# A change to a kernel

A Trainium2 kernel in raw Bass. Each change is traced through the code before it is run; then its result is given, and at the end why.

## The inputs

From the reference program:

~~~python
kernel_name = 'mk_adaln_d2_jaxref_r8_ba14d4'
~~~

The reference program's inputs, by name, type and shape:

~~~text
L0_attn_x: float32 [32, 256, 128]
L0_attn_Wq: float32 [128, 128]
L0_attn_Wk: float32 [128, 128]
L0_attn_Wv: float32 [128, 128]
L0_attn_Wo: float32 [128, 128]
L0_attn_ln_g: float32 [128]
L0_attn_ln_b: float32 [128]
L0_attn_head_scales: float32 [8]
L0_attn_head_dirs: float32 [8, 3]
L0_ffn_gate_w: bfloat16 [32, 128]
L0_ffn_bias: float32 [32]
L0_ffn_W1: bfloat16 [32, 128, 64]
L0_ffn_W3: bfloat16 [32, 128, 64]
L0_ffn_W2: bfloat16 [32, 64, 128]
L0_ffn_sw1: bfloat16 [64, 128]
L0_ffn_sw3: bfloat16 [64, 128]
L0_ffn_sw2: bfloat16 [128, 64]
L0_c: float32 [32, 128]
L0_wmod: float32 [128, 768]
L1_attn_Wk: float32 [128, 128]
L1_attn_bk: float32 [128]
L1_attn_Wq: float32 [128, 128]
L1_attn_bq: float32 [128]
L1_attn_Wv: float32 [128, 128]
L1_attn_bv: float32 [128]
L1_attn_Wbeta: float32 [16, 128]
L1_attn_bbeta: float32 [16]
L1_attn_conv_k: float32 [128, 4]
L1_attn_conv_q: float32 [128, 4]
L1_attn_conv_v: float32 [128, 4]
L1_attn_rms_w: float32 [8]
L1_attn_Wout: float32 [128, 128]
L1_attn_bout: float32 [128]
L1_ffn_norm_scale: float32 [128]
L1_ffn_w_router: float32 [8, 128]
L1_ffn_w_up: float32 [8, 704, 128]
L1_ffn_w_down: float32 [8, 128, 352]
L1_c: float32 [32, 128]
L1_wmod: float32 [128, 768]
~~~

## The kernel

This version passes the check below. Parts that the changes do not touch are left out, as marked.

~~~python
from contextlib import ExitStack
import numpy as np
import concourse.bass as bass
from concourse import mybir
F32 = mybir.dt.float32
BF16 = mybir.dt.bfloat16
U32 = mybir.dt.uint32
ALU = mybir.AluOpType
ACT = mybir.ActivationFunctionType
AX = mybir.AxisListType
B, T, D = 32, 256, 128
N = B * T
LN_EPS = 1e-5
RMS_EPS = 1e-6
CH = 512
NCH = N // CH
BPC = CH // T
H0, DH0 = 8, 16
GROUPS, PER = 2, 4
SLOT = 32
KB = T // SLOT
# ... lines 22 to 25 left out
H1, DH1, CONV = 16, 8, 4
# ... lines 27 to 85 left out
class Scope(ExitStack):
# ... lines 87 to 89 left out
    def sb(self, name, shape, dt=F32):
        return self.enter_context(self.nc.sbuf_tensor(f"{self.name}_{name}", shape, dt))
    def ps(self, name, shape=(128, 512), dt=F32):
        return self.enter_context(self.nc.psum_tensor(f"{self.name}_{name}", list(shape), dt))
    def sems(self, names, tag=""):
        made = {n: self.nc.alloc_semaphore(f"{self.name}_{n}{tag}") for n in names.split()}
        self.taken += made.values()
        return Named(made)
# ... lines 98 to 181 left out
PAR = 2
def load_phase(nc, dram, g):
    SIDE = PAR * TILES
    LAST = NCH // PAR - 1
    ROOT = Rstd.STEPS
    with Scope(nc, "load") as s:
        rows = s.sb("rows", [128, 4, PAR, TILES, D])
        unit = s.sb("unit", [128, PAR, TILES, D])
# ... lines 190 to 206 left out
        cols = lambda i, par: bass.ds(i * (PAR * CH) + par * CH, CH)
        both = range(PAR)
# ... lines 209 to 230 left out
                        last = nc.tensor.transpose(x_ps[par][:, 128 * r:128 * r + 128], rows[:, i % 4, par, r, :], g.t("ident"))
                    last.then_inc(k[par].x_turned, 1)
            def channels(i):
                for par in both:
                    pe.wait_ge(k[par].unit, i + 1)
                    if i > 0:
                        pe.wait_ge(k[par].modulated, i)
                    for r in range(TILES):
                        last = nc.tensor.transpose(channel[par][:, 128 * r:128 * r + 128], unit[:, par, r, :], g.t("ident"))
                    last.then_inc(k[par].by_channel, 1)
# ... lines 241 to 255 left out
                        last = nc.tensor.transpose(channel2[par][:, 128 * r:128 * r + 128], unit2[:, par, r, :], g.t("ident"))
# ... lines 257 to 386 left out
def attention_phase(nc, dram, g):
    with Scope(nc, "attn") as s:
# ... lines 389 to 411 left out
        PITCH = T + SLOT
        turned = s.sb("turned", [128, 2, GROUPS, KB * PITCH])
# ... lines 414 to 751 left out
        self.eng, self.sem, self.per, self.it, self.n = eng, sem, per, it, 0
    def __call__(self, ins, wait=True):
# ... lines 754 to 760 left out
TILES = CH // 128
ROW = D + E0
def route_phase(nc, dram, g):
    SIDE = PAR * TILES
    CHOICES = SIDE * K0
    LAST = NCH // PAR - 1
# ... lines 767 to 769 left out
    with Scope(nc, "route") as s:
        gate_w = s.sb("gate_w", [128, E0], BF16)
        gate_wf = s.sb("gate_wf", [128, E0])
        bias = s.sb("bias", [128, E0])
        iota = s.sb("iota", [128, CAP], BF16)
        before = s.sb("before", [128, 128], BF16)
# ... lines 776 to 779 left out
        unit = s.sb("unit", [128, PAR * CH])
# ... lines 781 to 785 left out
        rows = s.sb("rows", [128, 2, SIDE, ROW])
# ... lines 787 to 861 left out
                    last = nc.tensor.transpose(var[:, 128 * j:128 * j + 128], g.xnT[:, tile(i, j)], g.t("ident"))
# ... lines 863 to 906 left out
            def modulate(i):
                act.wait_ge(c.unit, i + 1)
                for j in range(PAR * BPC):
                    b = i * (PAR * BPC) + j
                    last = nc.scalar.activation(g.xnT[:, bass.ds(b * T, T)], unit[:, j * T:(j + 1) * T], ACT.Identity,
                                                scale=g.mod[:, 0, 4, bass.ds(b, 1)], bias=g.mod[:, 0, 3, bass.ds(b, 1)])
                last.then_inc(c.modulated, 1)
# ... lines 914 to 969 left out
        def _(dve):
# ... lines 971 to 974 left out
            nc.vector.tensor_copy(before[:, :], g.t("before")).then_inc(c.consts, 1)
# ... lines 976 to 980 left out
            def norm(i):
# ... lines 982 to 1073 left out
def experts_phase(nc, dram, g):
    LAST = E0 // PAR - 1
    AHEAD = 8
    with Scope(nc, "exp") as s:
# ... lines 1078 to 1085 left out
        rows = s.sb("rows", [128, E0 * ROW])
# ... lines 1087 to 1092 left out
        turned = s.ps("turned")
# ... lines 1094 to 1126 left out
        def _(pe):
            def turn(i):
                pe.wait_ge(gathered[i], 16 * PAR)
                pe.wait_ge(c.x_copied, i)
                for par in range(PAR):
                    e = i * PAR + par
                    last = nc.tensor.transpose(turned[:, par * 128:(par + 1) * 128], rows[:, e * ROW:e * ROW + D], g.t("ident"))
                last.then_inc(c.turned, 1)
# ... lines 1135 to 1173 left out
        def _(act):
            def copy_x(i):
                act.wait_ge(c.turned, i + 1)
                act.wait_ge(c.up, i)
                nc.scalar.activation(xgT[:, :, :].rearrange("p n t -> p (n t)"), turned[:, 0:PAR * 128], ACT.Copy).then_inc(c.x_copied, 1)
# ... lines 1179 to 1187 left out
            act.wait_ge(c.w_in, 64)
            nc.scalar.activation(sw2[:, :], sw2_bf[:, :], ACT.Copy).then_inc(c.sw_ready, 1)
            nc.scalar.activation(w2[:, :, :], w2_bf[:, :, :], ACT.Copy).then_inc(c.w2, 1)
# ... lines 1191 to 1198 left out
        def _(dve):
            dve.wait_ge(c.w_in, 64)
# ... lines 1201 to 1207 left out
            def output(i):
                dve.wait_ge(c.down, i + 1)
                for par in range(PAR):
                    e = i * PAR + par
                    nc.vector.tensor_scalar(y[:, e * D:(e + 1) * D], down[i % 2][:, par * D:(par + 1) * D],
                                            rows[:, e * ROW + D + e:e * ROW + D + e + 1], None, ALU.mult).then_inc(c.y, 1)
# ... lines 1214 to 1217 left out
            def add_shared(i):
                dve.wait_ge(c.shared, i + 1)
                for j in range(BPC):
                    b = i * BPC + j
                    x = g.xT[:, bass.ds(b * T, T)]
# ... lines 1223 to 1232 left out
GT = 8
def project_phase(nc, dram, g):
    LEAD = CONV - 1
    HEADS = H1
# ... lines 1237 to 1264 stand in the diff
        front = [s.ps(f"front{par}") for par in range(PAR)]
        made = [s.ps(f"made{n}") for n in range(4)]
# ... lines 1267 to 1275 stand in the diff
        cols = lambda i, par: bass.ds(i * (PAR * CH) + par * CH, CH)
        both = range(PAR)
# ... lines 1278 to 1309 stand in the diff
                    pe.wait_ge(k[par].x_added, i + 1)
                    x = g.xT[:, cols(i, par)]
                    for r in range(TILES):
                        last = nc.tensor.transpose(front[par][:, 128 * r:128 * r + 128], x[:, 128 * r:128 * r + 128], g.t("ident"))
                    last.then_inc(k[par].by_token, 1)
            def channels(i):
# ... lines 1316 to 1347 stand in the diff
                for par in both:
                    pe.wait_ge((k[par].sq0, k[par].sq1)[n], i + 1)
                    for r in range(TILES):
                        first = n * SUMS + par * TILES + r
                        last = nc.tensor.matmul(sums[:, first:first + SUMS - PAR * TILES + 1:PAR * TILES], sq[:, par, 128 * r:128 * r + 128],
                                                g.t("same_head")[:, 0:128:DH1], start=True, stop=True)
                    last.then_inc((k[par].sums0, k[par].sums1)[n], 1)
            def narrow(i):
                pe.wait_ge(c.inv_made, i + 1)
                if i > 0:
                    pe.wait_ge(k[0].q_done, i)
                for n in range(2):
# ... lines 1360 to 1452 stand in the diff
                    if n == 1:
                        act.wait_ge(k[par].sums0, i + 1)
                    elif i > 0:
                        act.wait_ge(k[par].sums1, i)
                    nc.scalar.activation(sq[:, par, :], kept[n][:, cols(i, par)], ACT.Square)\
                        .then_inc((k[par].sq0, k[par].sq1)[n], 1)
# ... lines 1459 to 1472 stand in the diff
            def narrow(i):
                act.wait_ge(c.narrow, i + 1)
                if i > 0:
# ... lines 1476 to 1516 stand in the diff
                    for j in range(BPC):
                        b = i * (PAR * BPC) + par * BPC + j
                        x = g.xT[:, bass.ds(b * T, T)]
                        last = nc.vector.scalar_tensor_tensor(x, front[par][:, j * T:(j + 1) * T],
                                                              g.mod[:, 0, 5, bass.ds(b, 1)], x, ALU.mult, ALU.add)
                    last.then_inc(k[par].x_added, 1)
            def statistics(i):
                for par in both:
                    dve.wait_ge(k[par].by_token, i + 1)
                    for r in range(TILES):
# ... lines 1527 to 1535 stand in the diff
            def roots(run, norm, lengths):
                some = slice(0 if norm is not None else SIDE, SIDE + 2 * SUMS if lengths is not None else SIDE)
                if norm is not None:
# ... lines 1539 to 1544 stand in the diff
                        dve.wait_ge(k[par].sums1, lengths + 1)
                    if lengths > 0:
                        dve.wait_ge(c.length, 3 * lengths)
                    nc.vector.tensor_scalar(root_v[:, SIDE:], sums[:, 0:2 * SUMS], 1e-30, None, ALU.max).then_inc(c.own, 1)
# ... lines 1549 to 1554 left out
                if norm is not None:
                    nc.vector.scalar_tensor_tensor(shift[:, :], moments[:, :, 0], -1.0, root_y[:, 0:SIDE], ALU.mult, ALU.mult)\
                        .then_inc(c.shift, 1)
            def convolve(i, n):
                for tap in range(LEAD):
                    for par in both:
                        done = (k[par].conv0, k[par].conv1)[n]
                        if tap == 0:
                            dve.wait_ge((k[par].padded0, k[par].padded1)[n], i + 1)
# ... lines 1564 to 1570 stand in the diff
                if i > 0:
                    dve.wait_ge(c.narrow, i)
                nc.vector.tensor_tensor(flat, root_v[:, SIDE:], root_y[:, SIDE:], ALU.mult).then_inc(c.length, 1)
                dve.wait_ge(c.length, 3 * i + 1)
# ... lines 1575 to 1578 left out
                queries = inv[:, 1].rearrange("p h (b r) -> p (h b) r", r=T // 128)
                nc.vector.tensor_tensor(queries, queries, g.t("inv_weight_t")[:, None, :]
                                        .to_broadcast([128, HEADS * PAR * BPC, T // 128]), ALU.mult).then_inc(c.inv_made, 1)
            def scale(i, n, par):
# ... lines 1583 to 1638 stand in the diff
                    pool.wait_ge(k[par].sig, i + 1)
                    v = g.vT[:, cols(i, par)]
                    nc.gpsimd.tensor_tensor(v, sig[:, par, :], v, ALU.mult).then_inc(k[par].v_part, 1)
                for par in both:
# ... lines 1643 to 1658 stand in the diff
    PAIRS = T // 2
    BODY = 2 * GT
    BODIES = T // BODY
    QUAD = 4
    QUADS = T // QUAD
    CHUNKS = 8
    RING = 8
    AHEAD = 3
    LATER = 5
    PRE = PAIRS // CHUNKS
    with Scope(nc, "delta") as s:
        W = s.sb("W", [128, RING, DH1, B])
        sW = s.sb("sW", [128, RING, COLS])
        A = s.sb("A", [128, 8, COLS])
        m1 = s.sb("m1", [128, 2, 2, DH1, HALF])
        m3 = s.sb("m3", [128, 2, QUAD, DH1, B])
# ... lines 1675 to 1679 left out
        k = s.sems("zeroed product overlap cut less pairs_ready b_in v_in scaled A m3 out_made evac")
        by_half = [s.sems("m1 u m2 W", h) for h in range(2)]
# ... lines 1682 to 1684 left out
        def by_token(x, first, count):
# ... lines 1686 to 1707 left out
        def _(pe):
# ... lines 1709 to 1712 left out
                nc.tensor.matmul(overlap(chunk), g.t("same_head"), prod[:, chunk % 2].rearrange("p b n -> p (b n)"),
                                 start=True, stop=True).then_inc(k.overlap, 1)
            pe.wait_ge(k.pairs_ready, CHUNKS)
            def values(i, pp, h):
                group = 2 * i + pp // 4
                if pp % 4 == 0 and h == 0:
                    pe.wait_ge(k.v_in, group + 1)
                moving = v_own[:, group % AHEAD, :, 2 * (pp % 4):2 * (pp % 4) + 2, some(h)].rearrange("p d t b -> p t d b")
                nc.tensor.matmul(corrections(h, pp % 2), g.t("same_head"), moving, start=True, stop=False)
            def correct(i, pp, h):
                pe.wait_ge(by_half[h].m1, 8 * i + pp + 1)
                nc.tensor.matmul(corrections(h, pp % 2), g.t("same_head"), m1[:, h].rearrange("p t d b -> p (t d b)"),
                                 start=False, stop=True).then_inc(by_half[h].u, 1)
# ... lines 1726 to 1753 left out
        def _(act):
            def rates(i, group):
                if late(i, 2 * i + group - 1):
                    for h in range(2):
                        act.wait_ge(by_half[h].m1, 4 * (2 * i + group - 1))
                first = BODY * i + GT * group
                nc.scalar.activation(b_ps[group % 2][:, 0:GT * B].rearrange("p (t b) -> p t b", b=B),
                                     by_token(g.bT, first, GT), ACT.Copy).then_inc(k.b_in, 1)
            def own_values(group, d):
# ... lines 1763 to 1765 left out
                ins = nc.scalar.activation(v_own[:, group % AHEAD, d], by_token(g.vT, GT * group, GT), ACT.Copy,
                                           scale=g.t("less_own")[:, d:d + 1])
                if d == DH1 - 1:
                    ins.then_inc(k.v_in, 1)
            def scale(step):
                act.wait_ge(by_half[1].W, step + 1)
                if step % 4 == 0 and step >= RING:
                    act.wait_ge(k.A, step - 4)
                nc.scalar.activation(sW[:, step % RING, :], W[:, step % RING].rearrange("p d b -> p (d b)"), ACT.Copy,
                                     scale=g.t("step")[:, bass.ds(step, 1)]).then_inc(k.scaled, 1)
# ... lines 1776 to 1807 left out
        def _(dve):
# ... lines 1809 to 1822 left out
            def product(i, pp, h):
# ... lines 1824 to 1829 left out
                rate = b_ps[pp // 4][:, 2 * (pp % 4) * B:(2 * (pp % 4) + 2) * B].rearrange("p (t b) -> p t b", b=B)
# ... lines 1831 to 1838 left out
            def update(i, pp, h, n):
                pair = 8 * i + pp
                step = 2 * pair + n
# ... lines 1842 to 1869 left out
        def _(pool):
# ... lines 1871 to 1877 left out
            def body(i):
                for t in range(BODY):
                    step = BODY * i + t
# ... lines 1881 to 1905 left out
    LAST = NCH // PAR - 1
# ... lines 1907 to 1920 left out
        pick = s.sb("pick", [128, SIDE, 128])
        on = s.sb("on", [128, PAR, CH])
        mixed = s.sb("mixed", [128, PAR, CH])
        unit = s.sb("unit", [128, PAR, TILES, D])
        h4 = s.sb("h4", [128, PAR, CH])
        rows = s.sb("rows", [128, 2, PAR, TILES, K1, ROW1])
# ... lines 1927 to 1938 left out
        before = s.sb("before", [128, 128], BF16)
# ... lines 1940 to 1956 left out
        front = [s.ps(f"front{par}") for par in range(PAR)]
# ... lines 1958 to 1969 left out
        cols = lambda i, par: bass.ds(i * (PAR * CH) + par * CH, CH)
        both = range(PAR)
# ... lines 1972 to 2007 left out
            def narrow(i):
                pe.wait_ge(c.newton, ROOT * (i + 1))
                if i > 0:
                    pe.wait_ge(c.narrow_out, i)
                    pe.wait_ge(k[0].mixed, i)
                nc.tensor.transpose(narrow_ps, root_y[:, i % 2, HEAD], g.t("ident")).then_inc(c.narrow, 1)
            def widen(i):
                pe.wait_ge(c.narrow_out, i + 1)
                for par in both:
                    if i > 0:
                        pe.wait_ge(k[par].mixed, i)
                    for r in range(TILES):
                        last = nc.tensor.matmul(mid[par][:, 128 * r:128 * r + 128], pick[:, par * TILES + r, :], inv_t[:, :],
                                                start=True, stop=True)
                    last.then_inc(k[par].wide, 1)
# ... lines 2023 to 2032 left out
                        last = nc.tensor.transpose(front[par][:, 128 * r:128 * r + 128], x[:, 128 * r:128 * r + 128], g.t("ident"))
                    last.then_inc(k[par].by_token, 1)
            def channels(i, par):
                pe.wait_ge(k[par].unit, i + 1)
                for r in range(TILES):
                    last = nc.tensor.transpose(front[par][:, 128 * r:128 * r + 128], unit[:, par, r, :], g.t("ident"))
                last.then_inc(k[par].by_channel, 1)
# ... lines 2040 to 2049 left out
                        nc.tensor.transpose(rowt[par][:, 128 * r:128 * r + 128], h, g.t("ident"))
# ... lines 2051 to 2103 left out
            def narrow(i):
                act.wait_ge(c.narrow, i + 1)
                if i > 0:
                    for par in both:
                        act.wait_ge(k[par].wide, i)
                nc.scalar.activation(inv_t[:, :], narrow_ps, ACT.Copy).then_inc(c.narrow_out, 1)
# ... lines 2110 to 2138 left out
            def square(i):
                if i > 0:
                    act.wait_ge(c.row_sums, i)
                for par in both:
                    act.wait_ge(k[par].modulated, i + 1)
                    nc.scalar.activation(sq[:, 1, par, :], h4[:, par, :], ACT.Square).then_inc(k[par].sq2, 1)
# ... lines 2145 to 2195 left out
            nc.vector.tensor_copy(before[:, :], g.t("before")).then_inc(c.consts, 1)
# ... lines 2197 to 2367 left out
                nc.gpsimd.tensor_scalar(pick[:, j, :], g.t("same_head"), g.t("less_own")[:, j:j + 1], -1.0, ALU.mult, ALU.mult)\
# ... lines 2369 to 2405 left out
def ffn_phase(nc, dram, g):
    P = len(HC)
    RING = 16
    AHEAD = 2
    BEHIND = 2
    WIDE = P * 128
    with Scope(nc, "ffn") as s:
# ... lines 2413 to 2439 left out
        def _(pe):
            def turn(n):
                par = n % 2
                pe.wait_ge(ring[n % RING].loaded, 16 * (n // RING + 1))
                if n >= 2:
                    pe.wait_ge(k[par].x_copied, n // 2)
                nc.tensor.transpose(x_ps[par][:, 0:128], xg[:, n % RING, 0:D], g.t("ident")).then_inc(k[par].turned, 1)
# ... lines 2447 to 2539 left out
def combine_phase(nc, dram, g, out):
    with Scope(nc, "comb") as s:
        rows = s.sb("rows", [128, PAR, K1, TILES, D])
# ... lines 2543 to 2546 left out
        by_channel = [s.ps(f"by_channel{par}") for par in range(PAR)]
# ... lines 2548 to 2551 left out
        cols = lambda i, par, first=0: bass.ds(i * (PAR * CH) + par * CH + first, CH)
        both = range(PAR)
# ... lines 2554 to 2569 left out
                        last = nc.tensor.transpose(by_channel[par][:, 128 * r:128 * r + 128], mixed[:, par, r, :], g.t("ident"))
# ... lines 2571 to 2579 left out
        def _(act):
# ... lines 2581 to 2589 left out
            for par in both:
                act.wait_ge(k[par].out, 16 * (NCH // PAR))
        @block.vector
        def _(dve):
            for i in range(0, NCH // PAR):
# ... lines 2595 to 2600 left out
                for par in both:
                    dve.wait_ge(k[par].part0, i + 1)
                    dve.wait_ge(k[par].part1, i + 1)
                    dve.wait_ge(k[par].turned, i)
                    nc.vector.tensor_tensor(mixed[:, par], part[:, par, 0], part[:, par, 1], ALU.add).then_inc(k[par].mixed, 1)
                for par in both:
                    dve.wait_ge(k[par].turned, i + 1)
                    dve.wait_ge(k[par].back, i)
# ... lines 2609 to 2614 left out
def launch_arrays(inputs):
# ... lines 2616 to 2628 left out
    turn = np.concatenate([np.arange(half, DH0), np.arange(half)])
    turned = lambda w: w.reshape(H0, DH0, D)[:, turn].reshape(D, D)
# ... lines 2631 to 2638 left out
    out["dirs"] = dirs.reshape(128, 1 + GROUPS, 128)
    out["hs"] = np.repeat(a["L0_attn_head_scales"].reshape(GROUPS, PER), SLOT, 1).T
    out["gate_w"] = a["L0_ffn_gate_w"].T
    out["gate_bias"] = a["L0_ffn_bias"][None, :]
    out["sw13"] = np.stack([a["L0_ffn_sw1"].T, a["L0_ffn_sw3"].T], 1)
    out["sw2"] = a["L0_ffn_sw2"].T
    out["w13"] = np.concatenate([a["L0_ffn_W1"], a["L0_ffn_W3"]], 2).transpose(1, 0, 2)
    out["w2"] = a["L0_ffn_W2"].transpose(1, 0, 2)
    out["w1_qkv"] = np.stack([a[f"L1_attn_W{n}"].T for n in "kqv"], 1)
# ... lines 2648 to 2653 stand in the diff
    out["w_up"] = a["L1_ffn_w_up"].reshape(E1 * 2, HID, D).transpose(2, 0, 1)
    down = np.zeros((E1, len(HC) * 128, D), np.float32)
    down[:, :HID] = a["L1_ffn_w_down"].transpose(0, 2, 1)
    out["w_down"] = down.reshape(E1, len(HC), 128, D).transpose(2, 0, 1, 3)
    return {k: np.ascontiguousarray(v) for k, v in out.items()}
def build(nc, dram, out):
    f, bf = constants()
    cols, nf = table_columns(f)
    cols_bf, nb = table_columns(bf)
    with ExitStack() as ctx:
# ... lines 2664 to 2666 left out
        def t(name):
            if name in cols:
                return g.tab[:, cols[name][0]:cols[name][1]]
            return g.tab_bf[:, cols_bf[name][0]:cols_bf[name][1]]
        g.t = t
        g.mod = ctx.enter_context(nc.sbuf_tensor("mod", [128, 2, 6, B], F32))
        g.xT = ctx.enter_context(nc.sbuf_tensor("xT", [128, N], F32))
        g.xnT = ctx.enter_context(nc.sbuf_tensor("xnT", [128, N], F32))
        g.slot_token = ctx.enter_context(nc.sbuf_tensor("slot_token", [128, E0], U32))
        g.rows = nc.dram_tensor("rows", (N + CAP, ROW), F32, kind="Internal").ap()
        g.acc = [nc.dram_tensor(f"acc{n}", (N + CAP, D), F32, kind="Internal").ap() for n in range(2)]
        g.x_kept = nc.dram_tensor("x_kept", (128, N), F32, kind="Internal").ap()
# ... lines 2679 to 2683 left out
        g.kT, g.vT = g.xT, g.xnT
        rates = ctx.enter_context(ExitStack())
        g.qT = rates.enter_context(nc.sbuf_tensor("qT", [128, N], F32))
        g.bT = rates.enter_context(nc.sbuf_tensor("bT", [128, N], F32))
# ... lines 2688 to 2707 left out
    dram = {name[3:]: nc.dram_tensor(name, a.shape, mybir.dt.from_np(a.dtype), kind="ExternalInput").ap()
            for name, a in arrays.items()}
# ... lines 2710 to 2712 left out
~~~

## The check

Each version is built for the chip and then run in the instruction-level simulator with its race detector on. The run must end, and the outputs must be finite and agree with the reference within bounds. A version can fail by a data race, a semaphore race, a deadlock, NaN or inf, wrong values, a read of memory that it has not written, or a refusal by the build. The simulator fills memory that was never written with NaN and refuses most reads of bytes that still belong to an earlier tile.

## Change 1, to the kernel above

~~~diff
--- before.py
+++ after.py
@@ -1237,28 +1237,28 @@
     SUMS = PAR * TILES * HEADS
     ROOT = Rstd.STEPS
     SIDE = PAR * TILES
-    RING = 4
     with Scope(nc, "proj") as s:
         w = s.sb("w", [128, 3, 128])
         wb = s.sb("wb", [128, H1])
         wb_wide = s.sb("wb_wide", [128, H1, DH1])
         bias = s.sb("bias", [128, 4])
         taps = s.sb("taps", [128, 3, CONV])
+        v_taps = s.sb("v_taps", [128, CONV, 128])
+        w_v = s.sb("w_v", [128, CONV, 128])
+        tap_sums = s.sb("tap_sums", [128, CONV])
+        v_bias = s.sb("v_bias", [128, 1])
+        v_fix = s.sb("v_fix", [128, LEAD])
         last_bias = s.sb("last_bias", [128, 3])
-        rows = s.sb("rows", [128, PAR, 2, TILES, D])
         stats = s.sb("stats", [128, PAR * TILES, 6])
         moments = s.sb("moments", [128, PAR * TILES, 2])
         root_v = s.sb("root_v", [128, SIDE + 2 * SUMS])
         root_y = s.sb("root_y", [128, SIDE + 2 * SUMS])
         root_t = s.sb("root_t", [128, SIDE + 2 * SUMS])
         shift = s.sb("shift", [128, PAR * TILES])
-        unit = s.sb("unit", [128, PAR, TILES, D])
-        h3 = s.sb("h3", [128, PAR, CH])
-        pad = s.sb("pad", [128, PAR, 3, BPC, LEAD + T])
+        h3 = s.sb("h3", [128, 2, PAR, BPC, LEAD + T])
+        pad = s.sb("pad", [128, 2, PAR, 2, BPC, LEAD + T])
         sq = s.sb("sq", [128, PAR, CH])
-        rate = s.sb("rate", [128, 2, PAR, CH])
         sig = s.sb("sig", [128, PAR, CH])
-        tapped = s.sb("tapped", [128, RING, BPC, T])
         inv = s.sb("inv", [128, 2, HEADS, PAR * TILES])
         inv_t = s.sb("inv_t", [128, 2, 128])
         pick = s.sb("pick", [128, PAR * TILES, 128])
@@ -1267,9 +1267,9 @@
         sums = s.ps("sums", (128, 512))
         wide = s.ps("wide")
         c = s.sems("w_in wide zeroed picks stats moments norm_v own guess newton shift length inv_made narrow narrow_out"
-                   " tapped tap_added")
-        k = [s.sems("rows_in summed turned x_added x_out by_token unit by_channel modulated made0 made1 made2 made3"
-                    " padded0 padded1 padded2 conv0 conv1 sq0 sq1 sums0 sums1 rate sig v_part v_done"
+                   " tap_sum v_ready")
+        k = [s.sems("rows_even rows_odd summed turned x_added x_out by_token unit by_channel modulated made0 made1 made2 made3"
+                    " padded0 padded1 kept_v fixed conv0 conv1 sq0 sq1 sums0 sums1 rate sig v_part v_done"
                     " wide0 wide1 k_done q_done b_done", par) for par in range(PAR)]
         block = s.block()
         LAST = NCH // PAR - 1
@@ -1278,32 +1278,49 @@
         kept = (g.xT, g.qT, g.xnT)
         def widened(n, par):
             return made[2 + n] if par else wide
+        def row_parts(i, par):
+            return [x[:, cols(i, par)].rearrange("p (r c) -> p r c", c=D) for x in (g.bT, g.qT)]
+        def unit(i, par):
+            return g.vT[:, cols(i, par)].rearrange("p (r c) -> p r c", c=D)
+        def moving(i, par):
+            return h3[:, i % 2, par, :, LEAD:LEAD + T]
+        def rounds(step):
+            for i in range(-3, LAST + 2):
+                step(i)
+        def there(i):
+            return 0 <= i <= LAST
         @block.sync
         def _(sp):
             for dst, name in ((w[:, :, :], "w1_qkv"), (wb[:, :], "w_beta"), (bias[:, :], "b1"), (taps[:, :, :], "taps")):
                 sp.dma_start(dst, dram[name]).then_inc(c.w_in, 16)
-            for i in range(0, NCH // PAR):
-                for par in both:
-                    if i > 0:
-                        sp.wait_ge(k[par].turned, i)
+            sp.dma_start(v_taps[:, :, :].rearrange("p k c -> p (k c)"), dram["v_taps"].to_broadcast([128, CONV * 128]))\
+                .then_inc(c.w_in, 16)
+            def rows_of(i):
+                for par in both:
+                    if i > 1:
+                        sp.wait_ge(k[par].summed, i - 1)
                     for n in range(2):
-                        sp.dma_start(rows[:, par, n], g.acc[n][cols(i, par), :].rearrange("(r p) c -> p r c", p=128))\
-                            .then_inc(k[par].rows_in, 16)
+                        sp.dma_start(row_parts(i, par)[n], g.acc[n][cols(i, par), :].rearrange("(r p) c -> p r c", p=128))\
+                            .then_inc((k[par].rows_even, k[par].rows_odd)[i % 2], 16)
+            rows_of(0)
+            rows_of(1)
+            for i in range(0, LAST + 1):
                 for par in both:
                     sp.wait_ge(k[par].x_added, i + 1)
                     sp.dma_start(g.x_kept[:, cols(i, par)], g.xT[:, cols(i, par)]).then_inc(k[par].x_out, 16)
+                if i + 2 <= LAST:
+                    rows_of(i + 2)
             for par in both:
                 sp.wait_ge(k[par].x_out, 16 * (NCH // PAR))
         @block.tensor
         def _(pe):
-            pe.wait_ge(c.wide, 2)
             def turn(i):
                 for par in both:
                     pe.wait_ge(k[par].summed, i + 1)
                     if i > 0:
                         pe.wait_ge(k[par].modulated, i)
                     for r in range(TILES):
-                        last = nc.tensor.transpose(front[par][:, 128 * r:128 * r + 128], rows[:, par, 0, r, :], g.t("ident"))
+                        last = nc.tensor.transpose(front[par][:, 128 * r:128 * r + 128], row_parts(i, par)[0][:, r, :], g.t("ident"))
                     last.then_inc(k[par].turned, 1)
             def back(i):
                 for par in both:
@@ -1316,32 +1333,34 @@
                 for par in both:
                     pe.wait_ge(k[par].unit, i + 1)
                     for r in range(TILES):
-                        last = nc.tensor.transpose(front[par][:, 128 * r:128 * r + 128], unit[:, par, r, :], g.t("ident"))
+                        last = nc.tensor.transpose(front[par][:, 128 * r:128 * r + 128], unit(i, par)[:, r, :], g.t("ident"))
                     last.then_inc(k[par].by_channel, 1)
             def make_k(i):
                 for par in both:
                     pe.wait_ge(k[par].modulated, i + 1)
                     if i > 0:
-                        pe.wait_ge(k[par].padded2, i)
-                    nc.tensor.matmul(made[par][:, :], w[:, 0, :], h3[:, par, :], start=True, stop=True).then_inc(k[par].made0, 1)
+                        pe.wait_ge(k[par].kept_v, i)
+                    nc.tensor.matmul(made[par][:, :], w[:, 0, :], moving(i, par), start=True, stop=True).then_inc(k[par].made0, 1)
             def make_q(i):
                 for par in both:
                     pe.wait_ge(k[par].modulated, i + 1)
                     if i > 0:
                         pe.wait_ge(k[par].rate, i)
-                    if i > 1:
-                        pe.wait_ge((k[1].k_done, k[1].q_done)[par], i - 1)
-                    nc.tensor.matmul(made[2 + par][:, :], w[:, 1, :], h3[:, par, :], start=True, stop=True)\
+                    if i > 2:
+                        pe.wait_ge((k[1].k_done, k[1].q_done)[par], i - 2)
+                    nc.tensor.matmul(made[2 + par][:, :], w[:, 1, :], moving(i, par), start=True, stop=True)\
                         .then_inc(k[par].made1, 1)
-            def make_v(i):
-                for par in both:
-                    pe.wait_ge(k[par].padded0, i + 1)
-                    nc.tensor.matmul(made[par][:, :], w[:, 2, :], h3[:, par, :], start=True, stop=True).then_inc(k[par].made2, 1)
             def make_beta(i):
                 for par in both:
                     pe.wait_ge(k[par].padded1, i + 1)
-                    nc.tensor.matmul(made[2 + par][:, :], wb_wide[:, :, :].rearrange("p h d -> p (h d)"), h3[:, par, :],
+                    nc.tensor.matmul(made[2 + par][:, :], wb_wide[:, :, :].rearrange("p h d -> p (h d)"), moving(i, par),
                                      start=True, stop=True).then_inc(k[par].made3, 1)
+            def make_v(i, par):
+                pe.wait_ge(k[par].padded0, i + 1)
+                for tap in range(CONV):
+                    last = nc.tensor.matmul(made[par][:, :], w_v[:, tap, :], h3[:, i % 2, par, :, tap:tap + T],
+                                            start=tap == 0, stop=tap == CONV - 1)
+                last.then_inc(k[par].made2, 1)
             def sum_squares(i, n):
                 if n == 0 and i > 0:
                     pe.wait_ge(c.own, i)
@@ -1360,93 +1379,90 @@
                     last = nc.tensor.transpose(wide[:, 128 * n:128 * n + 128], inv[:, n].rearrange("p h j -> p (h j)"), g.t("ident"))
                 last.then_inc(c.narrow, 1)
             def widen(i, n, par):
-                if n == 0 and par == 0:
+                if n == 0 and par == 1:
                     pe.wait_ge(c.narrow_out, i + 1)
                 if n == 1 and par == 0:
                     pe.wait_ge(k[0].k_done, i + 1)
                 if par == 1:
-                    pe.wait_ge(k[n].rate, min(i + 2, LAST + 1))
-                    if i == LAST:
+                    pe.wait_ge(k[n].rate, min(i + 3, LAST + 1))
+                    if i + 2 > LAST:
                         pe.wait_ge((k[1].k_done, k[1].q_done)[n], i)
                 for r in range(TILES):
                     last = nc.tensor.matmul(widened(n, par)[:, 128 * r:128 * r + 128], pick[:, par * TILES + r, :], inv_t[:, n, :],
                                             start=True, stop=True)
                 last.then_inc((k[par].wide0, k[par].wide1)[n], 1)
-            turn(0)
-            back(0)
-            channels(0)
-            make_k(0)
-            make_q(0)
-            turn(1)
-            pe.wait_ge(c.picks, PAR * TILES)
-            for i in range(0, LAST + 1):
-                make_v(i)
-                make_beta(i)
-                if i < LAST:
-                    back(i + 1)
-                sum_squares(i, 0)
-                if i < LAST:
-                    channels(i + 1)
-                if i > 0:
+            def step(i):
+                if i == -1:
+                    pe.wait_ge(c.wide, 2)
+                    pe.wait_ge(c.v_ready, 2)
+                if i == 1:
+                    pe.wait_ge(c.picks, PAR * TILES)
+                if there(i + 1):
+                    make_q(i + 1)
+                    make_k(i + 1)
+                    make_beta(i + 1)
+                    make_v(i + 1, 0)
+                if there(i + 2):
+                    channels(i + 2)
+                if there(i - 1):
                     narrow(i - 1)
+                if there(i + 1):
+                    make_v(i + 1, 1)
+                if there(i - 1):
+                    widen(i - 1, 0, 1)
                     widen(i - 1, 0, 0)
-                    widen(i - 1, 0, 1)
-                if i < LAST:
-                    make_k(i + 1)
-                if i + 2 <= LAST:
-                    turn(i + 2)
-                if i > 0:
+                if there(i):
+                    sum_squares(i, 0)
+                if there(i - 1):
                     widen(i - 1, 1, 1)
                     widen(i - 1, 1, 0)
-                sum_squares(i, 1)
-                if i < LAST:
-                    make_q(i + 1)
-            narrow(LAST)
-            widen(LAST, 0, 0)
-            widen(LAST, 0, 1)
-            widen(LAST, 1, 1)
-            widen(LAST, 1, 0)
+                if there(i + 3):
+                    turn(i + 3)
+                if there(i):
+                    sum_squares(i, 1)
+                if there(i + 3):
+                    back(i + 3)
+            rounds(step)
         @block.scalar
         def _(act):
-            act.wait_ge(c.wide, 2)
-            act.wait_ge(c.zeroed, 1)
             def norm(i):
                 act.wait_ge(c.shift, i + 1)
                 for par in both:
                     act.wait_ge(k[par].by_token, i + 1)
-                    if i > 0:
-                        act.wait_ge(k[par].by_channel, i)
                     for r in range(TILES):
                         j = par * TILES + r
-                        last = nc.scalar.activation(unit[:, par, r, :], front[par][:, 128 * r:128 * r + 128], ACT.Identity,
+                        last = nc.scalar.activation(unit(i, par)[:, r, :], front[par][:, 128 * r:128 * r + 128], ACT.Identity,
                                                     scale=root_y[:, j:j + 1], bias=shift[:, j:j + 1])
                     last.then_inc(k[par].unit, 1)
             def modulate(i):
                 for par in both:
                     act.wait_ge(k[par].by_channel, i + 1)
-                    if i > 0:
-                        act.wait_ge(k[par].made3, i)
+                    if i > 1:
+                        act.wait_ge(k[par].made2, i - 1)
                     for j in range(BPC):
                         b = i * (PAR * BPC) + par * BPC + j
-                        last = nc.scalar.activation(h3[:, par, j * T:(j + 1) * T], front[par][:, j * T:(j + 1) * T],
+                        last = nc.scalar.activation(h3[:, i % 2, par, j, LEAD:LEAD + T], front[par][:, j * T:(j + 1) * T],
                                                     ACT.Identity, scale=g.mod[:, 1, 1, bass.ds(b, 1)],
                                                     bias=g.mod[:, 1, 0, bass.ds(b, 1)])
                     last.then_inc(k[par].modulated, 1)
             def pads(i, n):
                 for par in both:
-                    if i > 0 and n < 2:
-                        act.wait_ge((k[par].conv0, k[par].conv1)[n], LEAD * i)
-                    elif i > 0:
-                        act.wait_ge(c.tapped, 2 * LEAD * i)
+                    if i > 1:
+                        act.wait_ge((k[par].conv0, k[par].conv1)[n], LEAD * (i - 1))
                     if n == 0:
                         act.wait_ge(k[par].x_out, 16 * (i + 1))
-                    act.wait_ge((k[par].made0, k[par].made1, k[par].made2)[n], i + 1)
-                    result = made[par + (2 if n == 1 else 0)]
-                    nc.scalar.activation(pad[:, par, n, :, LEAD:LEAD + T], result[:, :].rearrange("p (b t) -> p b t", t=T),
+                    act.wait_ge((k[par].made0, k[par].made1)[n], i + 1)
+                    result = made[par + 2 * n]
+                    nc.scalar.activation(pad[:, i % 2, par, n, :, LEAD:LEAD + T], result[:, :].rearrange("p (b t) -> p b t", t=T),
                                          ACT.Identity, bias=bias[:, n:n + 1])
                     nc.scalar.activation(kept[n][:, cols(i, par)], result[:, :], ACT.Identity, scale=taps[:, n, LEAD:CONV],
                                          bias=last_bias[:, n:n + 1])\
-                        .then_inc((k[par].padded0, k[par].padded1, k[par].padded2)[n], 1)
+                        .then_inc((k[par].padded0, k[par].padded1)[n], 1)
+            def keep_values(i):
+                for par in both:
+                    act.wait_ge(k[par].made2, i + 1)
+                    nc.scalar.activation(g.vT[:, cols(i, par)], made[par][:, :], ACT.Identity, bias=v_bias[:, 0:1])\
+                        .then_inc(k[par].kept_v, 1)
             def square(i, n):
                 for par in both:
                     act.wait_ge((k[par].conv0, k[par].conv1)[n], LEAD * (i + 1))
@@ -1459,14 +1475,11 @@
             def rates(i):
                 for par in both:
                     act.wait_ge(k[par].made3, i + 1)
-                    if i > 1:
-                        act.wait_ge(k[par].b_done, i - 1)
-                        act.wait_ge(k[par].v_done, i - 1)
-                    nc.scalar.activation(rate[:, i % 2, par, :], made[2 + par][:, :], ACT.Sigmoid, bias=bias[:, 3:4])\
+                    nc.scalar.activation(g.bT[:, cols(i, par)], made[2 + par][:, :], ACT.Sigmoid, bias=bias[:, 3:4])\
                         .then_inc(k[par].rate, 1)
             def sigmoid(i):
                 for par in both:
-                    act.wait_ge(c.tap_added, 2 * LEAD * i + 2 * (LEAD - 1) + par + 1)
+                    act.wait_ge(k[par].fixed, i + 1)
                     if i > 0:
                         act.wait_ge(k[par].v_part, i)
                     nc.scalar.activation(sig[:, par, :], g.vT[:, cols(i, par)], ACT.Sigmoid).then_inc(k[par].sig, 1)
@@ -1476,41 +1489,51 @@
                     for par in both:
                         act.wait_ge(k[par].wide1, i)
                 nc.scalar.activation(inv_t[:, :, :].rearrange("p n t -> p (n t)"), wide[:, 0:256], ACT.Copy).then_inc(c.narrow_out, 1)
-            def tap_values(i):
-                for tap in range(LEAD):
-                    for par in both:
-                        use = 2 * LEAD * i + 2 * tap + par
-                        act.wait_ge(k[par].padded2, i + 1)
-                        if use >= RING:
-                            act.wait_ge(c.tap_added, use - RING + 1)
-                        nc.scalar.activation(tapped[:, use % RING], pad[:, par, 2, :, tap:tap + T], ACT.Copy,
-                                             scale=taps[:, 2, tap:tap + 1]).then_inc(c.tapped, 1)
-            norm(0)
-            modulate(0)
-            for i in range(0, LAST + 1):
-                pads(i, 0)
-                pads(i, 1)
-                pads(i, 2)
-                rates(i)
-                square(i, 0)
-                if i > 0:
-                    sigmoid(i - 1)
-                if i < LAST:
-                    norm(i + 1)
-                if i > 0:
+            def step(i):
+                if i == -1:
+                    act.wait_ge(c.zeroed, 2)
+                    act.wait_ge(c.wide, 2)
+                    act.wait_ge(c.v_ready, 2)
+                if there(i + 1):
+                    pads(i + 1, 1)
+                    pads(i + 1, 0)
+                if there(i + 2):
+                    norm(i + 2)
+                if there(i + 1):
+                    rates(i + 1)
+                if there(i - 1):
                     narrow(i - 1)
-                if i < LAST:
-                    modulate(i + 1)
-                square(i, 1)
-                tap_values(i)
-            sigmoid(LAST)
-            narrow(LAST)
+                if there(i):
+                    square(i, 0)
+                if there(i + 2):
+                    modulate(i + 2)
+                if there(i):
+                    square(i, 1)
+                if there(i + 1):
+                    keep_values(i + 1)
+                if there(i):
+                    sigmoid(i)
+            rounds(step)
         @block.vector
         def _(dve):
-            nc.vector.memset(pad[:, :, :, :, 0:LEAD], 0.0).then_inc(c.zeroed, 1)
-            dve.wait_ge(c.w_in, 64)
-            nc.vector.tensor_copy(wb_wide[:, :, :], wb[:, :, None].to_broadcast([128, H1, DH1])).then_inc(c.wide, 1)
-            nc.vector.tensor_tensor(last_bias[:, :], bias[:, 0:3], taps[:, :, LEAD], ALU.mult).then_inc(c.wide, 1)
+            nc.vector.memset(pad[:, :, :, :, :, 0:LEAD].rearrange("p a b n j t -> p (a b n j) t"), 0.0).then_inc(c.zeroed, 1)
+            nc.vector.memset(h3[:, :, :, :, 0:LEAD].rearrange("p a b j t -> p (a b j) t"), 0.0).then_inc(c.zeroed, 1)
+            def prepare():
+                dve.wait_ge(c.w_in, 80)
+                nc.vector.tensor_copy(wb_wide[:, :, :], wb[:, :, None].to_broadcast([128, H1, DH1])).then_inc(c.wide, 1)
+                nc.vector.tensor_tensor(last_bias[:, :], bias[:, 0:3], taps[:, :, LEAD], ALU.mult).then_inc(c.wide, 1)
+                nc.vector.tensor_tensor(w_v[:, :, :], w[:, 2, :][:, None, :].to_broadcast([128, CONV, 128]), v_taps[:, :, :], ALU.mult)\
+                    .then_inc(c.v_ready, 1)
+                nc.vector.tensor_copy(tap_sums[:, 0:1], taps[:, 2, 0:1]).then_inc(c.tap_sum, 1)
+                for n in range(1, CONV):
+                    dve.wait_ge(c.tap_sum, n)
+                    nc.vector.tensor_tensor(tap_sums[:, n:n + 1], tap_sums[:, n - 1:n], taps[:, 2, n:n + 1], ALU.add)\
+                        .then_inc(c.tap_sum, 1)
+                dve.wait_ge(c.tap_sum, CONV)
+                for t in range(LEAD):
+                    nc.vector.scalar_tensor_tensor(v_fix[:, t:t + 1], tap_sums[:, LEAD - 1 - t:LEAD - t], -1.0, bias[:, 2:3],
+                                                   ALU.mult, ALU.mult)
+                nc.vector.tensor_tensor(v_bias[:, :], tap_sums[:, LEAD:CONV], bias[:, 2:3], ALU.mult).then_inc(c.v_ready, 1)
             def add_experts(i):
                 for par in both:
                     dve.wait_ge(k[par].turned, i + 1)
@@ -1527,9 +1550,6 @@
                         last = nc.vector.bn_stats(stats[:, par * TILES + r, :], front[par][:, 128 * r:128 * r + 128])
                 last.then_inc(c.stats, 1)
                 dve.wait_ge(c.stats, i + 1)
-                if i > 0:
-                    for par in both:
-                        dve.wait_ge(k[par].unit, i)
                 for j in range(PAR * TILES):
                     last = nc.vector.bn_aggr(moments[:, j, :], stats[:, j, :])
                 last.then_inc(c.moments, 1)
@@ -1539,6 +1559,9 @@
                     dve.wait_ge(c.moments, norm + 1)
                     nc.vector.tensor_scalar(root_v[:, 0:SIDE], moments[:, :, 1], LN_EPS, None, ALU.add).then_inc(c.norm_v, 1)
                     dve.wait_ge(c.norm_v, norm + 1)
+                    if norm > 0:
+                        for par in both:
+                            dve.wait_ge(k[par].unit, norm)
                 if lengths is not None:
                     for par in both:
                         dve.wait_ge(k[par].sums0, lengths + 1)
@@ -1564,7 +1587,7 @@
                         else:
                             dve.wait_ge(done, LEAD * i + tap)
                         out = kept[n][:, cols(i, par)].rearrange("p (b t) -> p b t", t=T)
-                        nc.vector.scalar_tensor_tensor(out, pad[:, par, n, :, tap:tap + T], taps[:, n, tap:tap + 1], out,
+                        nc.vector.scalar_tensor_tensor(out, pad[:, i % 2, par, n, :, tap:tap + T], taps[:, n, tap:tap + 1], out,
                                                        ALU.mult, ALU.add).then_inc(done, 1)
             def invert(i):
                 flat = inv[:, :, :, :].rearrange("p n h j -> p (n h j)")
@@ -1583,56 +1606,47 @@
                 dve.wait_ge((k[par].wide0, k[par].wide1)[n], i + 1)
                 x = kept[n][:, cols(i, par)]
                 nc.vector.tensor_tensor(x, widened(n, par)[:, :], x, ALU.mult).then_inc((k[par].k_done, k[par].q_done)[n], 1)
-            def scales(i):
-                scale(i, 0, 0)
-                scale(i, 0, 1)
-                scale(i, 1, 1)
-                scale(i, 1, 0)
-            add_experts(0)
-            statistics(0)
-            roots(0, 0, None)
-            for i in range(0, LAST + 1):
-                if i < LAST:
-                    add_experts(i + 1)
-                convolve(i, 0)
-                if i < LAST:
-                    statistics(i + 1)
-                roots(i + 1, i + 1 if i < LAST else None, i - 1 if i > 0 else None)
-                if i > 0:
+            def step(i):
+                if i >= -2:
+                    roots(i + 2, i + 2 if there(i + 2) else None, i - 1 if there(i - 1) else None)
+                if i == -2:
+                    prepare()
+                if there(i - 1):
                     invert(i - 1)
-                convolve(i, 1)
-                if i > 0:
-                    scales(i - 1)
-            roots(LAST + 2, None, LAST)
-            invert(LAST)
-            scales(LAST)
+                if there(i):
+                    convolve(i, 0)
+                    convolve(i, 1)
+                if there(i - 1):
+                    scale(i - 1, 0, 0)
+                    scale(i - 1, 1, 0)
+                    scale(i - 1, 1, 1)
+                if there(i + 3):
+                    add_experts(i + 3)
+                if there(i - 1):
+                    scale(i - 1, 0, 1)
+                if there(i + 3):
+                    statistics(i + 3)
+            rounds(step)
         @block.gpsimd
         def _(pool):
             def sum_rows(i):
                 for par in both:
-                    pool.wait_ge(k[par].rows_in, 32 * (i + 1))
-                    nc.gpsimd.tensor_tensor(rows[:, par, 0], rows[:, par, 0], rows[:, par, 1], ALU.add).then_inc(k[par].summed, 1)
-            sum_rows(0)
-            for j in range(PAR * TILES):
-                nc.gpsimd.tensor_scalar(pick[:, j, :], g.t("same_head"), g.t("less_own")[:, j:j + 1], -1.0, ALU.mult, ALU.mult)\
-                    .then_inc(c.picks, 1)
-            pool.wait_ge(c.wide, 2)
-            sum_rows(1)
-            def add_taps(i):
-                for tap in range(LEAD):
-                    for par in both:
-                        use = 2 * LEAD * i + 2 * tap + par
-                        pool.wait_ge(c.tapped, use + 1)
-                        if tap > 0:
-                            pool.wait_ge(c.tap_added, use - 1)
-                        out = g.vT[:, cols(i, par)].rearrange("p (b t) -> p b t", t=T)
-                        nc.gpsimd.tensor_tensor(out, out, tapped[:, use % RING], ALU.add)\
-                            .then_inc(c.tap_added, 1)
+                    pool.wait_ge((k[par].rows_even, k[par].rows_odd)[i % 2], 32 * (i // 2 + 1))
+                    one, other = row_parts(i, par)
+                    nc.gpsimd.tensor_tensor(one, one, other, ALU.add).then_inc(k[par].summed, 1)
+            def fix(i):
+                for par in both:
+                    pool.wait_ge(k[par].kept_v, i + 1)
+                    if i == 0:
+                        pool.wait_ge(c.v_ready, 2)
+                    v = g.vT[:, cols(i, par)].rearrange("p (b t) -> p b t", t=T)[:, :, 0:LEAD]
+                    nc.gpsimd.tensor_tensor(v, v, v_fix[:, None, :].to_broadcast([128, BPC, LEAD]), ALU.add).then_inc(k[par].fixed, 1)
             def rates_of_keys(i):
                 for par in both:
                     pool.wait_ge(k[par].k_done, i + 1)
-                    pool.wait_ge(k[par].rate, i + 1)
-                    nc.gpsimd.tensor_tensor(g.bT[:, cols(i, par)], g.kT[:, cols(i, par)], rate[:, i % 2, par, :], ALU.mult)\
+                    pool.wait_ge(k[par].v_done, i + 1)
+                    rate = g.bT[:, cols(i, par)]
+                    nc.gpsimd.tensor_tensor(rate, g.kT[:, cols(i, par)], rate, ALU.mult)\
                         .then_inc(k[par].b_done, 1)
             def values(i):
                 for par in both:
@@ -1643,16 +1657,23 @@
                     pool.wait_ge(k[par].v_part, i + 1)
                     pool.wait_ge(k[par].rate, i + 1)
                     v = g.vT[:, cols(i, par)]
-                    nc.gpsimd.tensor_tensor(v, v, rate[:, i % 2, par, :], ALU.mult).then_inc(k[par].v_done, 1)
-            for i in range(0, LAST + 1):
-                if i + 2 <= LAST:
-                    sum_rows(i + 2)
-                if i > 0:
+                    nc.gpsimd.tensor_tensor(v, v, g.bT[:, cols(i, par)], ALU.mult).then_inc(k[par].v_done, 1)
+            def step(i):
+                if i == -3:
+                    sum_rows(0)
+                if i == -2:
+                    for j in range(PAR * TILES):
+                        nc.gpsimd.tensor_scalar(pick[:, j, :], g.t("same_head"), g.t("less_own")[:, j:j + 1], -1.0, ALU.mult, ALU.mult)\
+                            .then_inc(c.picks, 1)
+                if there(i - 1):
                     values(i - 1)
+                if there(i):
+                    fix(i)
+                if 1 <= i + 4 <= LAST:
+                    sum_rows(i + 4)
+                if there(i - 1):
                     rates_of_keys(i - 1)
-                add_taps(i)
-            values(LAST)
-            rates_of_keys(LAST)
+            rounds(step)
 def delta_phase(nc, dram, g):
     COLS = B * DH1
     HALF = B // 2
@@ -2648,6 +2669,7 @@
     out["w_beta"] = a["L1_attn_Wbeta"].T
     out["b1"] = np.stack([a[f"L1_attn_b{n}"] for n in "kqv"] + [np.repeat(a["L1_attn_bbeta"], DH1)], 1)
     out["taps"] = np.stack([a[f"L1_attn_conv_{n}"] for n in "kqv"], 1)
+    out["v_taps"] = a["L1_attn_conv_v"].T.reshape(1, -1)
     out["w1_out"] = a["L1_attn_Wout"].T
     out["cols1"] = np.stack([np.tile(a["L1_attn_rms_w"], H1), a["L1_attn_bout"], a["L1_ffn_norm_scale"]], 1)
     out["router"] = a["L1_ffn_w_router"].T
~~~

### Trace

1. Hunks in order.
- Allocations: `rows`, `unit`, `rate`, `tapped` go; `v_taps`, `w_v`, `tap_sums`, `v_bias`, `v_fix` come; `h3` and `pad` gain a slot `i % 2`, `h3` gains LEAD columns.
- Semaphores: `tap_sum v_ready rows_even rows_odd kept_v fixed` replace `tapped tap_added rows_in padded2`.
- Helpers: rows land in `g.bT`, `g.qT`; `unit` in `g.vT`.
- SP: fifth load, `rows_of` two trips ahead.
- PE: `make_v` is four accumulated taps; new waits in `make_k`, `make_q`, `widen`; `step` order.
- ACT: `keep_values` new, `rates` writes `g.bT`, `tap_values` removed.
- DVE: two memsets, `prepare`, `unit` wait moved into `roots`.
- Pool: `fix` new, `add_taps` removed, `bT` in place.
- Host: `v_taps`.

2. Sizes: LAST = 16/2 − 1 = 7, TILES 4, LEAD 3, steps −3..8. Per partition, about 66 KiB goes (rows, unit, h3, pad, rate, tapped) and about 29 KiB comes. Six semaphores of `k` and `c` come against four names removed; net growth is 4.

3. Row semaphores. `rows_of(i+2)` waits `summed >= i+1`, which follows `sum_rows(i)` and its wait for `32 * (i // 2 + 1)`. For i = 2: trip 0's 32 were awaited before trip 2's DMAs issue, so 64 means both landed. Each parity has one trip in flight. `w_in` 80 is five DMAs, awaited in full.

4. Newton counts. `roots(i + 2, …)` runs at steps −2..8 as runs 0..10, consecutive. Runs 0–2 and onward to 7 carry a norm; runs 3..10 carry lengths 0..7, so no run is empty. How `run` feeds `guess`/`newton` is in left-out lines.

5. Life of `g.qT` columns i: DMA, read by `sum_rows(i)`, written by `pads(i,1)`. Is the write after the read? `pads` waits `made1 >= i+1` ← `modulated` ← `by_channel` ← `unit` ← `by_token` ← `x_added` ← `turned` ← `summed >= i+1`. The chain holds. `g.bT` columns i: read by `turn(i)`, overwritten by `rates(i)` after `made3`, downstream of the same `turned`. `values` waits `rate`; `rates_of_keys` waits `v_done`, so the rate is read before it is overwritten.

6. `g.vT` columns i: `norm(i)` writes, `channels(i)` reads after `unit`, `keep_values(i)` writes after `made2` ← `padded0` ← `made0` ← `modulated` ← `by_channel`. Then `fix` waits `kept_v`, `sigmoid` waits `fixed`, `values` waits `sig`. Each column range is used once. Whether this phase still reads the old `xnT` cannot be seen beyond the printed lines, which show no such read.

7. `h3` slot reuse. `modulate(i)` waits `made2 >= i-1`, i.e. `make_v(i-2, par)`, the last PE reader of that slot. The Trainium skill, "PSUM — Partial Sum Buffer", states matmuls complete in program order, so `make_q/k/beta(i-2)` are done too. Lead columns: zeroed at start, ACT waits `zeroed >= 2` at step −1, `make_v(0)` waits `padded0` from after that. `pad` slot: `pads(i)` waits `conv >= 3(i-1)`, the end of `convolve(i-2)`.

8. Banks. `made[par]`: `make_k(i)` waits `kept_v >= i`, `make_v` waits `padded0`. `made[2+par]`: `make_q(j)` waits `rate >= j` and `k[1].k_done/q_done >= j-2`, the scales of trip j−3, widened at step j−2, the last widening before step j−1; correct. `widen(i,n,1)` waits `rate >= i+3`: `rates(i+2)`, the same step. For i = 6, 7 no `make_q` lies between, and the wait `done >= i` covers it; for i = 5, `make_q(7)` waited `>= 5`. `wide`: `widen(i,0,0)` follows the `narrow_out` wait now placed in `widen(i,0,1)`, issued first. `front`: `turn(i)` waits `modulated >= i`.

9. Cycle? Step s, PE: make_q, make_k, beta (needs ACT `pads(s+1,1)`), make_v0, `channels(s+2)` (ACT `norm(s+2)` ← DVE `roots`, first in its step). `roots` needs `moments` and `sums1` from step s−1 and `unit >= s+2` from ACT step s−1. `narrow` needs `invert`; ACT `rates`, `narrow`, `square0` (DVE `convolve(s,0)`, pads from step s−1), `modulate`, `square1` (`sums0`). DVE scales: PE issues widen 01, 00, sums0, 11, then 10 needing `k[0].k_done`, the first scale. `add_experts(s+3)` needs `turn` ← `modulated`, `summed >= s+4` from Pool step s−1. Pool's `sum_rows(s+4)` needs SP, which needs `x_added >= s+3`, `summed >= s+3`, both earlier. `fix(s)` needs `kept_v` from step s−1. At the start `prepare` (step −2) precedes the waits of step −1. No loop appears.

10. `roots` overwrites `root_y[:, SIDE:]` after `invert` read it, behind `length >= 3*lengths`; `root_y[:, 0:SIDE]` and `shift` behind `unit >= norm`. The removed wait in `statistics` protected `moments`, read by DVE `shift` of trip i−1; `bn_aggr(i)` follows `by_token` ← … `turn(i)` ← `modulated >= i` ← `norm(i-1)` ← `shift`. Covered.

11. `v_ready` counts. Increment 1 is `w_v`, increment 2 is `v_bias`; all waits ask for 2, the total. The three `v_fix` writes carry no increment and precede `v_bias` on DVE. The PSUM page calls the VectorE queue strict FIFO, and the kernel's `last.then_inc` idiom in `add_experts` rests on the same in-order completion. `tap_sums` reads each have a wait; `bias`, `w` come under `w_in >= 80`.

12. Values. With taps a0..a3, the true output at t is Σ a_tap·(Wh+b)[t+tap−3], zero for negative positions. The matmuls give the Wh part: `w_v[:, tap, c] = w[:,2,c]·conv_v[c,tap]`, and `v_taps` transposed is (k c) as rearranged. `v_bias` adds b·(a0+…+a3). At t = 0 taps 0..2 are missing: `tap_sums[:, 2]`, index LEAD−1−0 = 2, negated. t = 1: index 1; t = 2: index 0. Correct.

13. Legality. `moving` is [128, 2, 256] strided, 512 columns into one bank; matmuls in `values` of `delta_phase` take multi-dimensional moving operands against the same kind of output. `make_v(i,0)` closes its group before other banks open. The memsets merge (a b n j) with uniform stride 259, giving three dimensions. Pool touches only SBUF. The DMA broadcast of [1,512] repeats a source, which the Trainium skill, "DMA: Bandwidth & Descriptors", allows; how the builder treats `to_broadcast` on a DRAM pattern is not printed.

14. `square(i,0)` writes `sq` after `sums1 >= i`; `sum_squares(i,0)` waits `own >= i`, roots of lengths i−1 at the same step's start. `sig` reuse waits `v_part >= i`. `pads(i,0)` overwrites `xT` after `x_out >= 16(i+1)`; the next `x_out` DMA, trip i+1, needs only `x_added >= i+2` (DVE step i−2), while `pads(i,0)` waits at ACT step i−1.

15. Following that: `x_added` for trip i+1 comes from `add_experts(i+1)` at step i−2. SP then issues store i+1 without any wait on store i or on ACT's wait for `16(i+1)`, which sits one step later. Both increment `k[par].x_out`. Between them SP runs only `rows_of(i+2)`, waiting on `summed`; nothing awaits `x_out`. In the old order `add_experts(i+1)` likewise could precede, but `turn(i+1)`, `rows` trip i+1 were also ungated by `x_out`: `turn(1)` precedes `pads(0,0)`, so that exposure existed for trip 0–1. There, however, store 1 needed `add_experts(1)` ← `turn(1)` ← `modulated >= 1` only, so the old code shares it in form. The DMA page warns that two DMAs in flight on one semaphore can fill the count early: `x_out >= 16` may be met by parts of stores 0 and 1. Here the window widens: by ACT step −1, stores 0 and 1 are both issued, a full step apart.

16. Weighing. Counts, banks and values close. The open item is `act.wait_ge(k[par].x_out, 16 * (i + 1))`, with store i+1 unordered against that wait on every trip; the passing version has the same unordered pair, which weakens it but does not close it. A pass is forecast narrowly, this wait being the riskiest; a semaphore race would be the failure.

Verdict before the run: it passes the check (chance of passing: 57 in 100).

### Result

The version failed with a semaphore race.

~~~text
SemaphoreRace: Activation (I-13991) waits for semaphore $122 proj_x_out0 >= 16, which can be met by SP (I-13058) (incremented it to 16) and also by SP (I-13068) (incremented it to 32): on hardware the wait may pass after either.
~~~

## Trying a fix

Step 15 found it: Activation I-13991 is the `pads(0, 0)` wait for 16, SP I-13058 store 0 and I-13068 store 1, both on `proj_x_out0`. Store 1 must be ordered after store 0's increments; a wait in SP's store loop supplies that for both `par`.

~~~diff
--- before.py
+++ after.py
@@ -1308,4 +1308,6 @@
                 for par in both:
                     sp.wait_ge(k[par].x_added, i + 1)
+                    if i > 0:
+                        sp.wait_ge(k[par].x_out, 16 * i)
                     sp.dma_start(g.x_kept[:, cols(i, par)], g.xT[:, cols(i, par)]).then_inc(k[par].x_out, 16)
                 if i + 2 <= LAST:
~~~

Before store i, SP now waits for `16 * i`, all increments of the earlier stores of that `par`. Each later increment therefore follows those that `pads` counts, and the counts stay the same. The new wait depends only on stores already issued, so it adds no cycle. No space or semaphore is added. The row loads alternate semaphores and are awaited before reuse. The remaining risk is another fault behind this one, in the reordered steps or left-out lines. Chance of passing: 85 in 100.

The patched version passed the check.

The run confirms that the store wait closes the reported race and that no second fault showed; the patched version was not run on a chip. The patch cures the fault. It gives up the overlap of successive stores of one `par`. "Store 1 must be ordered after store 0's increments" is too strong: order after Activation's wait also serves, and so would alternating semaphores, as the rows have.

## Why change 1 failed

The Trainium skill, "DMA: Bandwidth & Descriptors", asks for one semaphore per in-flight transfer: single engine increments of two stores can mix, so on a chip `pads(0, 0)` may overwrite `xT` early. Before the change, SP queued rows 1 behind store 0, and store 1 needed them (`rows_in` → `summed` → `turned` → `x_added`). Increments land after that engine's earlier writes, which likely explains why the version before the change passed with the same wait (no run isolates this).

The trace in hindsight. Step 15 found the wait and the pair of stores, then discounted them: "store 1 needed `add_experts(1)` ← `turn(1)` ← `modulated >= 1` only, so the old code shares it in form". The word "only" is false: `turn` also has `pe.wait_ge(k[par].summed, i + 1)`. Writing out both SP orders would have shown that `rows_of(1)`, now ahead of the loop, no longer stands between the two stores.

Step 16 then rested on "the passing version has the same unordered pair", which falls with it, and forecast a pass.

Step 2's "about 66 KiB goes" is about 44 KiB (8 + 4 + 4 + 12.1 + 8 + 8); about 28 KiB comes, so space still shrinks. The trace named no second fault, and the patched version showed none.

To carry over. When a change deepens a pipeline or issues loads earlier, take each semaphore shared by successive DMAs, including unchanged ones, and find the chain that puts the increments of transfer i+1 after those of transfer i, or after the wait that counts transfer i. If no such chain remains in the new order and an engine waits for less than the total of the transfers in flight, expect a semaphore race even though the same lines passed before.
